# Cross-attention layer with layer norms and a block-quantised gated feed-forward

A Trainium2 kernel in raw Bass, and a series of changes to it. Each change is traced through the code, then its result is given.

The kernel software-pipelines over batches: while one batch runs attention in four head groups of thirteen key tiles, events for the next batch (loading, layer norm, projections) and for the previous one (output projection, feed-forward, store) are interleaved with it. SP issues the DMAs, PE the matmuls and transposes, ACT the PSUM copies, `Exp` and `Tanh`, DVE the reductions, normalisation and scaling, and Pool the BF16 splits, the rsqrt by `pow` and the rounding. Queries and keys are split into three BF16 parts and stacked on partitions, and three further rows carry the negated row maximum, so that one matmul gives the shifted scores. The PSUM tile `work` is shared in rounds that `work_filled` and `work_drained` count. Order between engines comes from semaphores, most of whose targets `count` derives from the batch and a per-batch number of increments.

## The inputs

The reference program's inputs, by name, type and shape:

~~~text
x: float32 [16, 512, 256]
ctx_768: float32 [16, 1601, 192]
L0_xattn_Wq: float32 [256, 256]
L0_xattn_Wk: float32 [192, 256]
L0_xattn_Wv: float32 [192, 256]
L0_xattn_Wo: float32 [256, 256]
L0_xattn_bo: float32 [256]
L0_ffn_w_gate: float32 [704, 256]
L0_ffn_w_up: float32 [704, 256]
L0_ffn_w_down: float32 [256, 704]
~~~

## The kernel

This version passes the check below. Parts that the changes do not touch are left out, as marked.

~~~python
from contextlib import ExitStack
import concourse.bass as bass
from concourse import mybir
F32 = mybir.dt.float32
BF16 = mybir.dt.bfloat16
I32 = mybir.dt.int32
ALU = mybir.AluOpType
ACT = mybir.ActivationFunctionType
AX_X = mybir.AxisListType.X
P = 128
HEADS, HEAD_DIM = 16, 16
PER_GROUP = 4
PHASES = HEADS // PER_GROUP
D = HEADS * HEAD_DIM
NQ = 512
QT = NQ // P
BLOCK = 16
LN_EPS = 1e-5
SCORE_SCALE = HEAD_DIM ** -0.5
STACK = [(0, 0), (0, 1), (0, 2), (1, 0), (1, 1), (2, 0)]
SROWS = len(STACK) * HEAD_DIM
SHIFT = 3
TINY = 1e-12
BELOW_TIE = 1.0 - 2.0 ** -22
ROUNDER = 1.5 * 2.0 ** 22
EXPONENT_BITS = 0x7F800000
PIECES = 4
PIECE_SLOTS = 10
# ... lines 29 to 31 left out
    def put(h, *event):
        at.setdefault(h, []).append(event)
# ... lines 34 to 96 left out
ROUNDS = {"heads_T", "out_proj", "xq_T", "gate_up", "h_T", "down", "heads_out", "maxima",
          "x_T", "ctx_T", "q_proj", "k_proj", "v_proj", "w_T", "bias"}
def build(nc, x, ctx_768, Wq, Wk, Wv, Wo, bo, w_gate, w_up, w_down, out):
    B = x.shape[0]
    NK, C = ctx_768.shape[1:]
    F = w_gate.shape[0]
    KEY_TILES = -(-NK // P)
    TAIL = NK - (KEY_TILES - 1) * P
    C1 = C - P
    FT = -(-F // P)
    FTAIL = F - (FT - 1) * P
    STEPS = PHASES * KEY_TILES
    HALF = 2 * KEY_TILES
    KW = NK + NK % 2
    V1 = HEAD_DIM + 1
    assert B % 2 == 0 and B >= 4 and D == 2 * P and KEY_TILES == 13 and FT == 6
    def key_rows(m):
        return P if m < KEY_TILES - 1 else TAIL
    def chunk(c):
        a = c * NQ
        return a, min(NQ, NK - a)
    CHUNKS = -(-NK // NQ)
    piece_at = [NK * c // PIECES for c in range(PIECES + 1)]
    NPIECE = PER_GROUP * QT * PIECES
    GW = 256
    gate_w = [min(GW, F - j * GW) for j in range(-(-F // GW))]
    EVENTS = {kind: events(kind, KEY_TILES, len(gate_w)) for kind in ("first", "middle", "last", "tail")}
    PROLOGUE = ([("load_x",), ("load_ctx", 0), ("load_ctx", 1), ("bias",), ("ln1_stats",), ("ln1_apply",),
# ... lines 125 to 129 left out
    EARLY = len(PROLOGUE) - 7
    def order(kind):
        if kind == "start":
            return PROLOGUE + [("maxima", 0)]
        return [e for h in sorted(EVENTS[kind]) for e in EVENTS[kind][h]]
    ROUND = {k: {e: n for n, e in enumerate(e for e in order(k) if e[0] in ROUNDS)}
             for k in ("start", "first", "middle", "last", "tail")}
    R_START, R_FIRST, R_BODY = (len(ROUND[k]) for k in ("start", "first", "middle"))
    assert R_START + R_FIRST >= R_BODY
    def count(batch, per, k):
        reg, n = batch
        return n * per + k if reg is None else reg * (2 * per) + (n * per + k)
    def later(batch, n):
        return batch[0], batch[1] + n
    def at_start(batch):
        return batch[0] is None and batch[1] == 0
    def index(batch):
        return count(batch, 1, 0)
    def rounds_before(kind, batch, event):
        n = ROUND[kind][event]
        if kind == "start":
            return n
        if kind == "first":
            return R_START + n
        extra = R_START + R_FIRST - R_BODY
        if kind == "tail":
            n += len(ROUND["last"])
            batch = later(batch, -1)
        return count(batch, R_BODY, extra + n)
    def rounds_until(kind, batch, event):
        n = rounds_before(kind, batch, event)
        return n + 1
    ctx = ExitStack()
    with ctx:
        def sb(name, shape, dt):
            return ctx.enter_context(nc.sbuf_tensor(name, shape, dt))
        def ps(name, shape, dt):
            return ctx.enter_context(nc.psum_tensor(name, shape, dt))
        def sem(name):
            return ctx.enter_context(nc.semaphore(name))
# ... lines 170 to 172 left out
        q_parts = sb("q_parts", [P, 2, 3, NQ], BF16)
        v_ones = sb("v_ones", [P, 2, KEY_TILES, HEADS, V1], F32)
        probs = sb("probs", [P, 2, PER_GROUP, NQ], F32)
        piece_max = sb("piece_max", [P, PER_GROUP * QT, PIECES], F32)
        neg_max = sb("neg_max", [P, PER_GROUP * QT], F32)
        neg_rest = sb("neg_rest", [P, PER_GROUP * QT], F32)
        neg_parts = sb("neg_parts", [P, P // (PER_GROUP * QT), PER_GROUP * QT], BF16)
        neg_rows = sb("neg_rows", [SHIFT * PER_GROUP * QT, P], BF16)
        group_out = sb("group_out", [P, NQ], F32)
        inv_sum = sb("inv_sum", [P, QT, PER_GROUP], F32)
        heads = sb("heads", [P, 2, QT, D], F32)
        wq_sb = sb("wq_sb", [P, 2, D], F32)
        wo_sb = sb("wo_sb", [P, 2, D], F32)
# ... lines 186 to 215 left out
        h_T = sb("h_T", [P, FT, P], F32)
        y = sb("y", [P, 2, D], F32)
        ident = sb("ident", [P, P], F32)
        ident16 = sb("ident16", [P, P], BF16)
        minus_half = sb("minus_half", [P, QT], F32)
        eps = sb("eps", [P, QT], F32)
        pause = sb("pause", [P, 1], F32)
        zeros = sb("zeros", [P, NQ], F32)
        piece_ps = ps("piece_ps", [P, 2, 512], F32)
        score_ps = ps("score_ps", [P, 2, 2, 512], F32)
        out_ps = ps("out_ps", [P, 512], F32)
        work = ps("work", [P, 512], F32)
        work_filled = sem("work_filled")
# ... lines 229 to 263 left out
        KSTACKED = 16 * len(STACK)
        block = ctx.enter_context(nc.Block())
        def run(eng, body):
            body("first", (None, 0))
            with eng.Fori(0, (B - 2) // 2) as i:
                body("middle", (i, 1))
                body("middle", (i, 2))
            body("last", (None, B - 1))
            body("tail", (None, B))
        def piece_range(m):
            if not 1 <= m <= PIECE_SLOTS:
                return 0, 0, 0
            a, b = NPIECE * (m - 1) // PIECE_SLOTS, NPIECE * m // PIECE_SLOTS
            return a, (a + b) // 2, b
        x_rows = x.rearrange("b (p t) d -> b p t d", t=QT)
        out_rows = out.rearrange("b (p t) d -> b p t d", t=QT)
        def resid_batch(kind, batch):
            return later(batch, -1)
        def w_view(i):
            if i < 6:
                return h[0:(P if i < FT - 1 else FTAIL), i % 2, 0:2 * D]
            return h[:, i % 2, :]
        @block.sync
        def _(sp):
            sp.dma_start(wq_sb[:], Wq.rearrange("(k p) n -> p k n", p=P)).then_inc(proj_loaded, 16)
            sp.dma_start(wo_sb[:], Wo.rearrange("(k p) n -> p k n", p=P)).then_inc(proj_loaded, 16)
            for dst, src in ((wk_sb, Wk), (wv_sb, Wv)):
                sp.dma_start(dst[:, 0, :], src[0:P, :]).then_inc(proj_loaded, 16)
                sp.dma_start(dst[P - C1:P, 1, :], src[P:C, :]).then_inc(proj_loaded, 16)
            sp.dma_start(bias_row[:], bo.rearrange("(a d) -> a d", a=1)).then_inc(proj_loaded, 16)
            def load_w(i):
                n = i % 2
                if i >= 2:
                    sp.wait_ge(work_filled, rounds_until("first", (None, 0), ("w_T", i - 2, 1 if i - 2 > 5 else 0)))
                if i < 6:
                    rows = P if i < FT - 1 else FTAIL
                    for u, w in enumerate((w_gate, w_up)):
                        sp.dma_start(h[0:rows, n, u * D:(u + 1) * D], w[i * P:i * P + rows, :]).then_inc(w_loaded[n], 16)
                else:
                    r = i - 6
                    sp.dma_start(h[:, n, :], w_down[r * P:(r + 1) * P, :]).then_inc(w_loaded[n], 16)
            def handle(kind, batch, event):
                nxt = (None, 0) if kind == "start" else later(batch, 1)
                name = event[0]
                if name == "load_x":
                    body_before_done(kind, batch, ("x_T", 1))
                    sp.dma_start(x_in[:], x_rows[index(nxt)]).then_inc(x_loaded, 16)
                elif name == "load_ctx":
                    c = event[1]
                    a, w = chunk(c)
                    if c >= 2:
                        sp.wait_ge(work_filled, rounds_until(kind, batch, ("ctx_T", c - 2, 1)))
                    else:
                        body_before_done(kind, batch, ("ctx_T", c + 2, 1))
# ... lines 318 to 325 left out
                elif name == "load_resid":
                    body_before_done(kind, batch, None)
                    sp.dma_start(resid[:], x_rows[index(resid_batch(kind, batch))]).then_inc(resid_loaded, 16)
                elif name == "stack":
                    g = event[1]
                    par = g % 2
                    of = nxt if g == 0 else batch
                    half, first = g // 2, g % 2 * PER_GROUP
                    if kind == "start":
                        parts_split(of, half)
                    if kind != "start" and (kind != "first" or g != 1):
                        done = g - 1 if g else PHASES - 1
                        sp.wait_ge(scores_ready, count(batch, 2 * STEPS, 2 * KEY_TILES * done))
                    for j in range(PER_GROUP):
                        rows = slice((first + j) * HEAD_DIM, (first + j + 1) * HEAD_DIM)
                        for n, (qp, kp) in enumerate(STACK):
                            to = slice(n * HEAD_DIM, (n + 1) * HEAD_DIM)
                            sp.dma_start(q_stack[to, par, j, :], q_parts[rows, half, qp, :]).then_inc(q_stacked[par][j], 16)
                            sp.dma_start(k_stack[to, par, j, 0:NK], k_parts[rows, half, kp, 0:NK]).then_inc(k_stacked[par][j], 16)
                elif name == "maxima":
                    g = event[1]
                    sp.wait_ge(work_drained, rounds_until(kind, batch, event))
                    for n in range(SHIFT):
                        r = PER_GROUP * QT
                        if n == 1 and g % 2 and (g == 1 or kind != "last"):
                            parts_split(*((batch, 1) if g == 1 else (nxt, 0)))
                        sp.dma_start(q_stack[SROWS + n:SROWS + n + 1, g % 2, :, :].rearrange("o j (t c) -> o (j t) c", c=P),
                                     neg_rows[n * r:(n + 1) * r, :]).then_inc(shift_loaded[g % 2], 16)
                elif name == "w_T" and event[1] + 2 < 8 and (event[1] < 6 or event[2] == 1):
                    load_w(event[1] + 2)
                elif name == "down":
                    t = event[1]
                    sp.wait_ge(work_drained, rounds_until(kind, batch, event))
                    sp.dma_start(out_rows[index(resid_batch(kind, batch)), :, t, :], y[:, t % 2, :]).then_inc(y_free[t % 2], 16)
            def parts_split(of, half):
                sp.wait_ge(split_step, count(of, 4 * (CHUNKS + 1), 2 * (CHUNKS + 1) * (half + 1)))
            def body_before_done(kind, batch, start_event):
                if kind == "first":
                    sp.wait_ge(work_filled, rounds_until("start", None, start_event))
                elif kind != "start":
                    sp.wait_ge(scores_ready, count(batch, 2 * STEPS, 0))
            for event in PROLOGUE + [("maxima", 0)]:
                handle("start", (None, -1), event)
            load_w(0)
            load_w(1)
            def body(kind, batch):
                for _, es in sorted(EVENTS[kind].items()):
                    for e in es:
                        handle(kind, batch, e)
            run(sp, body)
            for n in range(2):
                sp.wait_ge(y_free[n], 16 * (B * QT // 2 + 1))
        @block.tensor
        def _(pe):
            def open_round(kind, batch, event):
                n = rounds_before(kind, batch, event)
                if not (isinstance(n, int) and n == 0):
                    pe.wait_ge(work_drained, n)
            def handle(kind, batch, event):
                nxt = (None, 0) if kind == "start" else later(batch, 1)
# ... lines 386 to 394 left out
                elif name == "x_T":
                    k = event[1]
                    pe.wait_ge(ln1_step, count(nxt, 3, 3))
                    for t in range(QT):
                        last = pe.transpose(work[:, t * P:(t + 1) * P], x_in[:, t, k * P:(k + 1) * P], ident[:])
                elif name == "ctx_T":
                    c, part = event[1:]
                    pe.wait_ge(ctx_loaded[c % 2], count(nxt, 32, 16 * (c // 2 + 1)))
                    a, w = chunk(c)
                    lo = 0 if part == 0 else C - P
# ... lines 405 to 418 left out
                        r, a = key_rows(m), m * P
                        pe.matmul(work[0:r, u * D:(u + 1) * D], ctx_T[:, 0, a:a + r], wv_sb[:, 0, :], start=True, stop=False)
                        last = pe.matmul(work[0:r, u * D:(u + 1) * D], ctx_T[P - C1:P, 1, a:a + r], wv_sb[P - C1:P, 1, :], start=False, stop=True)
                elif name == "maxima":
                    g = event[1]
                    pe.wait_ge(shift_step, count(nxt if g == 0 else batch, 5 * PHASES, 5 * (g + 1)))
                    last = pe.transpose(work[:, 0:P // 2].bitcast(BF16), neg_parts[:].rearrange("p s r -> p (s r)"), ident16[:])
                elif name == "heads_out":
                    g = event[1]
                    pe.wait_ge(group_taken, count(old if g == PHASES - 1 else batch, PHASES, g + 1))
                    for t in range(QT):
                        last = pe.transpose(work[:, t * P:(t + 1) * P], group_out[:, t * P:(t + 1) * P], ident[:])
                elif name == "heads_T":
# ... lines 432 to 467 left out
                            last = pe.transpose(work[0:n, (c % 4) * P:(c % 4 + 1) * P], h[:, i % 2, c * P:c * P + n], ident[:])
                last.then_inc(work_filled, 1)
            def scores(batch, g, m):
                par, r, step = g % 2, key_rows(m), g * KEY_TILES + m
                if m == 0:
                    if g == 0 and at_start(batch):
                        pe.wait_ge(cleared, 3)
                    pe.wait_ge(shift_loaded[par], count(batch, 96, 48 * (g // 2 + 1)))
                for pair in range(2):
                    if not at_start(batch) or step:
                        pe.wait_ge(probs_ready, count(batch, 2 * STEPS, 2 * step - 1 + pair))
                    for u in range(2):
                        j = 2 * pair + u
                        last = pe.matmul(score_ps[0:r, pair, u, :], k_stack[:, par, j, m * P:m * P + r],
                                         q_stack[:, par, j, :], start=True, stop=True)
                    last.then_inc(scores_ready, 1)
            def weighted(batch, g, m):
                r, step = key_rows(m), g * KEY_TILES + m
                pe.wait_ge(probs_ready, count(batch, 2 * STEPS, 2 * step + 2))
                if m == 0:
                    if g or not at_start(batch):
                        pe.wait_ge(group_taken, count(batch, PHASES, g))
                for j in range(PER_GROUP):
                    last = pe.matmul(out_ps[32 * j:32 * j + V1, :], v_ones[0:r, batch[1] % 2, m, PER_GROUP * g + j, :],
                                     probs[0:r, step % 2, j, :], start=(m == 0), stop=(m == KEY_TILES - 1))
                last.then_inc(pv_done, 1)
            def pieces(batch, g, a, b):
                par = g % 2
                for n in range(a, b):
# ... lines 497 to 501 left out
                    if not at_start(batch) or at >= 2:
                        pe.wait_ge(pieces_max, count(batch, PHASES * NPIECE, at - 1))
                    lo, hi = piece_at[c], piece_at[c + 1]
                    pe.matmul(piece_ps[:, n % 2, 0:hi - lo], q_stack[0:SROWS, par, j, t * P:(t + 1) * P],
# ... lines 506 to 539 left out
        def _(act):
            def handle(kind, batch, event):
# ... lines 542 to 544 left out
                if name not in ROUNDS or name in ("out_proj", "down", "heads_out"):
                    return
                act.wait_ge(work_filled, rounds_until(kind, batch, event))
                if name == "bias":
                    act.copy(bias[:], work[:, 0:D]).then_inc(work_drained, 1)
                elif name == "x_T":
                    act.copy(x_T[:, event[1], :], work[:]).then_inc(work_drained, 1)
                elif name == "ctx_T":
                    c, part = event[1:]
                    a, w = chunk(c)
                    lo = 0 if part == 0 else P - C1
                    act.copy(ctx_T[lo:P, part, a:a + w], work[lo:P, 0:w]).then_inc(work_drained, 1)
                elif name == "q_proj":
                    act.copy(q_parts[:, event[1], 0, :], work[:]).then_inc(part0_ready, 1)
                elif name == "k_proj":
                    e, c = event[1:]
                    a, w = chunk(c)
                    act.copy(k_parts[:, e, 0, a:a + w], work[:, 0:w]).then_inc(part0_ready, 1)
                elif name == "v_proj":
                    m = 2 * event[1]
                    n = min(2, KEY_TILES - m)
                    r = key_rows(m)
                    if kind == "start" and m == 0:
                        act.wait_ge(const_ready, 9)
                    act.copy(v_ones[0:r, nxt[1] % 2, m:m + n, :, 0:HEAD_DIM],
                             work[0:r, 0:n * D].rearrange("p (m h d) -> p m h d", m=n, h=HEADS)).then_inc(work_drained, 1)
                elif name == "maxima":
                    n = SHIFT * PER_GROUP * QT
                    act.copy(neg_rows[:], work[0:n, 0:P // 2].bitcast(BF16)).then_inc(work_drained, 1)
                elif name == "heads_T":
                    act.copy(heads_T[:], work[:, 0:D].rearrange("p (k t) -> p k t", k=2)).then_inc(work_drained, 1)
                elif name == "xq_T":
                    act.copy(xq_T[:], work[:, 0:D].rearrange("p (k t) -> p k t", k=2)).then_inc(work_drained, 1)
                elif name == "gate_up":
                    w = gate_w[event[2]]
                    act.activation(tanh_g[:, 0:w], work[:, 0:w], ACT.Tanh, scale=0.5).then_inc(tanh_ready, 1)
                elif name in ("h_T", "w_T"):
                    i, part = event[1:]
                    if name == "w_T" and i < 6:
                        rows = P if i < FT - 1 else FTAIL
                        act.copy(wgu_T[:, :, :, i * P:i * P + rows].rearrange("p k u r -> p u k r"),
                                 work[:].rearrange("p (u k r) -> p u k r", u=2, k=2)[:, :, :, 0:rows]).then_inc(work_drained, 1)
                        return
                    to = h_T[:, :, :] if name == "h_T" else wd_T[:, :, (i - 6) * P:(i - 5) * P]
                    if part == 0:
                        act.copy(to[:, 0:4, :], work[:].rearrange("p (c t) -> p c t", c=4)).then_inc(work_drained, 1)
                    else:
                        act.copy(to[:, 4, :], work[:, 0:P])
                        act.copy(to[0:FTAIL, 5, :], work[0:FTAIL, P:2 * P]).then_inc(work_drained, 1)
            def exp(batch, g, m):
                r, step = key_rows(m), g * KEY_TILES + m
                for pair in range(2):
                    act.wait_ge(scores_ready, count(batch, 2 * STEPS, 2 * step + pair + 1))
                    if pair == 0 and (not at_start(batch) or step >= 2):
                        act.wait_ge(pv_done, count(batch, STEPS, step - 1))
                    act.activation(probs[0:r, step % 2, 2 * pair:2 * pair + 2, :], score_ps[0:r, pair, :, :],
                                   ACT.Exp, scale=SCORE_SCALE).then_inc(probs_ready, 1)
            def take_group(batch, g):
                act.wait_ge(pv_done, count(batch, STEPS, KEY_TILES * (g + 1)))
                act.copy(group_out[:], out_ps[:]).then_inc(group_taken, 1)
# ... lines 605 to 625 left out
        def fp4_blocks(ap):
            return ap.rearrange("p (n k) -> p n k", k=BLOCK)
        def over_block(ap, n):
            return ap.rearrange("p (n o) -> p n o", o=1).broadcast_to([ap.shape[0], n, BLOCK])
        @block.vector
        def _(dve):
            def fp4_max(src, small, done, base):
                amax, scale, inv = (small[:, i, :] for i in range(3))
                dve.tensor_reduce(amax, fp4_blocks(src), AX_X, ALU.max, apply_absolute_value=True).then_inc(done, 1)
                dve.wait_ge(done, base(1))
                dve.tensor_scalar(scale, amax, 1.0 / 6.0, TINY, ALU.mult, ALU.max).then_inc(done, 1)
                dve.wait_ge(done, base(2))
                dve.reciprocal(amax, scale).then_inc(done, 1)
                dve.wait_ge(done, base(3))
                dve.tensor_scalar(inv, amax, BELOW_TIE, None, ALU.mult).then_inc(done, 1)
            def fp4_scale(src, small, done, base):
                dve.wait_ge(done, base(4))
                n = src.shape[1] // BLOCK
                dve.tensor_tensor(fp4_blocks(src), fp4_blocks(src), over_block(small[:, 2, :], n), ALU.mult).then_inc(done, 1)
            def fp4_grid(src, grid, done, base):
                dve.wait_ge(done, base(5))
                dve.tensor_scalar(grid.bitcast(I32), src.bitcast(I32), EXPONENT_BITS, None, ALU.bitwise_and).then_inc(done, 1)
                dve.wait_ge(done, base(6))
                dve.tensor_scalar(grid, grid, 1.0, ROUNDER, ALU.max, ALU.mult).then_inc(done, 1)
            def handle(kind, batch, event):
                nxt = (None, 0) if kind == "start" else later(batch, 1)
# ... lines 652 to 654 left out
                if name == "ln1_stats":
                    dve.wait_ge(x_loaded, count(nxt, 16, 16))
                    for t in range(QT):
                        last = dve.bn_stats(stats[:, t, :], x_in[:, t, :])
                    last.then_inc(ln1_step, 1)
                    dve.wait_ge(ln1_step, count(nxt, 3, 1))
                    dve.memset(pause[:], 0.0)
                    for t in range(QT):
                        last = dve.bn_aggr(mean_var[:, t, :], stats[:, t, :])
                    last.then_inc(ln1_step, 1)
                elif name == "ln1_apply":
                    dve.wait_ge(ln1_rstd, count(nxt, 2, 2))
                    for t in range(QT):
                        last = dve.tensor_scalar(x_in[:, t, :], x_in[:, t, :], mean_var[:, t, 0:1], rstd[:, t:t + 1],
                                                 ALU.subtract, ALU.mult)
                    last.then_inc(ln1_step, 1)
                elif name in ("q_proj", "k_proj"):
# ... lines 672 to 674 left out
                    else:
                        n, (a, w), parts = (CHUNKS + 1) * half + 1 + event[2], chunk(event[2]), k_parts
                    dve.wait_ge(part0_ready, count(nxt, 2 * (CHUNKS + 1), n + 1))
                    if not (kind == "start" and n < 2):
                        dve.wait_ge(split_step, count(nxt, 4 * (CHUNKS + 1), 2 * n - 2))
                    dve.tensor_tensor(rest[:, n % 2, 0:w], work[:, 0:w], parts[:, half, 0, a:a + w],
                                      ALU.subtract).then_inc(work_drained, 1)
                elif name == "maxima":
                    g = event[1]
                    of = nxt if g == 0 else batch
                    step = (lambda k: count(of, 5 * PHASES, 5 * g + k))
                    dve.wait_ge(pieces_max, count(of, PHASES * NPIECE, NPIECE * (g + 1)))
                    dve.tensor_reduce(neg_max[:], piece_max[:], AX_X, ALU.max, negate=True).then_inc(shift_step, 1)
                    dve.wait_ge(shift_step, step(1))
                    dve.tensor_copy(neg_parts[:, 0, :], neg_max[:]).then_inc(shift_step, 1)
                    dve.wait_ge(shift_step, step(2))
                    dve.tensor_tensor(neg_rest[:], neg_max[:], neg_parts[:, 0, :], ALU.subtract).then_inc(shift_step, 1)
                    dve.wait_ge(shift_step, step(3))
                    dve.tensor_copy(neg_parts[:, 1, :], neg_rest[:]).then_inc(shift_step, 1)
                    dve.wait_ge(shift_step, step(4))
                    dve.tensor_tensor(neg_parts[:, 2, :], neg_rest[:], neg_parts[:, 1, :], ALU.subtract).then_inc(shift_step, 1)
                elif name == "heads_out":
                    g = event[1]
# ... lines 698 to 700 left out
                    dve.reciprocal(inv_sum[:], v[:, :, :, HEAD_DIM]).then_inc(inv_ready, 1)
                    dve.wait_ge(inv_ready, count(of, PHASES, g + 1))
                    w = PER_GROUP * HEAD_DIM
                    to = heads[:, of[1] % 2, :, g * w:(g + 1) * w].rearrange("p t (j c) -> p t j c", j=PER_GROUP)
                    dve.tensor_tensor(to, v[:, :, :, 0:HEAD_DIM],
                                      inv_sum[:].rearrange("p t (j o) -> p t j o", o=1).broadcast_to([P, QT, PER_GROUP, HEAD_DIM]),
                                      ALU.mult).then_inc(work_drained, 1)
                elif name == "out_proj":
                    t = event[1]
                    filled()
                    dve.wait_ge(resid_ready, count(old, 1, 1))
                    dve.tensor_tensor(x1[:, t, :], work[:, 0:D], resid[:, t, :], ALU.add).then_inc(work_drained, 1)
                    dve.wait_ge(work_drained, rounds_until(kind, batch, event))
                    dve.bn_stats(stats2[:], x1[:, t, :]).then_inc(ln2_step, 1)
                    dve.wait_ge(ln2_step, count(old, 3 * QT, 3 * t + 1))
                    dve.memset(pause[:], 0.0)
                    dve.bn_aggr(mean_var2[:], stats2[:]).then_inc(ln2_step, 1)
                elif name == "ln2_apply":
                    t = event[1]
                    dve.wait_ge(ln2_rstd, count(old, 2 * QT, 2 * (t + 1)))
                    dve.tensor_scalar(xq[:], x1[:, t, :], mean_var2[:, 0:1], rstd2[:], ALU.subtract, ALU.mult).then_inc(ln2_step, 1)
                    dve.wait_ge(ln2_step, count(old, 3 * QT, 3 * t + 3))
                    fp4_max(xq[:], xq_small, xq_step, lambda k: count(old, 7 * QT, 7 * t + k))
# ... lines 724 to 727 left out
                elif name == "gate_up":
# ... lines 729 to 731 left out
                    dve.scalar_tensor_tensor(out=silu_g[:, 0:w], in0=tanh_g[:, 0:w], scalar=1.0, in1=work[:, 0:w],
                                             op0=ALU.add, op1=ALU.mult).then_inc(silu_step, 1)
                    dve.wait_ge(silu_step, count(old, n * QT, n * t + j + 1))
                    dve.scalar_tensor_tensor(out=h[:, t % 2, j * GW:j * GW + w], in0=silu_g[:, 0:w], scalar=0.5,
                                             in1=work[:, GW:GW + w], op0=ALU.mult, op1=ALU.mult).then_inc(work_drained, 1)
                elif name in ("h_max", "h_scale", "h_grid"):
                    t = event[1]
                    base = (lambda k: count(old, 7 * QT, 7 * t + k))
                    src = h[:, t % 2, :]
                    if name == "h_max":
                        dve.wait_ge(work_drained, rounds_until(kind, batch, ("gate_up", t, len(gate_w) - 1)))
                        fp4_max(src, h_small, h_step, base)
                    elif name == "h_scale":
# ... lines 745 to 762 left out
                elif name == "down":
                    t = event[1]
                    filled()
                    dve.wait_ge(y_free[t % 2], count(old, 32, 16 * (t // 2 + 1)))
                    dve.tensor_tensor(y[:, t % 2, :], work[:, 0:D], x1[:, t, :], ALU.add).then_inc(work_drained, 1)
            def reduce_pieces(batch, g, a, b):
                for n in range(a, b):
                    c = n % PIECES
                    dve.wait_ge(pieces_ready, count(batch, PHASES * NPIECE, g * NPIECE + n + 1))
                    dve.tensor_reduce(piece_max[:, n // PIECES, c:c + 1], piece_ps[:, n % 2, 0:piece_at[c + 1] - piece_at[c]],
                                      AX_X, ALU.max).then_inc(pieces_max, 1)
            dve.memset(out_ps[:], 0.0).then_inc(cleared, 1)
            dve.memset(neg_parts[:], 0.0).then_inc(cleared, 1)
            dve.memset(k_stack[SROWS:SROWS + SHIFT, :, :, :], 1.0).then_inc(cleared, 1)
            for n in range(2):
                dve.memset(y[:, n, :], 0.0).then_inc(y_free[n], 16)
            for n, event in enumerate(PROLOGUE):
                handle("start", (None, -1), event)
                if n >= EARLY:
# ... lines 782 to 805 left out
        def _(pool):
            pool.memset(ident[:], 0.0).then_inc(const_ready, 1)
            pool.memset(ident16[:], 0.0).then_inc(const_ready, 1)
            pool.memset(v_ones[:, :, :, :, HEAD_DIM:V1], 1.0).then_inc(const_ready, 1)
            pool.memset(minus_half[:], -0.5).then_inc(const_ready, 1)
            pool.memset(ones_row[:], 1.0).then_inc(const_ready, 1)
            pool.memset(eps[:], LN_EPS).then_inc(const_ready, 1)
            pool.memset(zeros[:], 0.0).then_inc(const_ready, 1)
            pool.wait_ge(const_ready, 7)
            for m in (ident, ident16):
                pool.affine_select(out=m[:], in_=m[:], compare_op=ALU.not_equal, fill=1.0, base=0,
                                   pattern=[[-1, P]], channel_multiplier=1).then_inc(const_ready, 1)
            def fp4_round(src, grid, scale, ready, total, done, base):
                pool.wait_ge(ready, total)
                pool.tensor_tensor(src, src, grid, ALU.add).then_inc(done, 1)
                pool.wait_ge(done, base(1))
                pool.tensor_tensor(src, src, grid, ALU.subtract).then_inc(done, 1)
                pool.wait_ge(done, base(2))
                n = src.shape[1] // BLOCK
                pool.tensor_tensor(fp4_blocks(src), fp4_blocks(src), over_block(scale, n), ALU.mult).then_inc(done, 1)
            def handle(kind, batch, event):
                nxt = (None, 0) if kind == "start" else later(batch, 1)
                old = later(batch, -1)
                name = event[0]
                if name == "ln1_stats":
                    pool.wait_ge(ln1_step, count(nxt, 3, 2))
                    pool.tensor_tensor(rstd[:], mean_var[:, :, 1], eps[:], ALU.add).then_inc(ln1_rstd, 1)
                    pool.wait_ge(ln1_rstd, count(nxt, 2, 1))
                    pool.tensor_tensor(rstd[:], rstd[:], minus_half[:], ALU.pow).then_inc(ln1_rstd, 1)
                elif name in ("q_proj", "k_proj"):
                    half = event[1]
                    if name == "q_proj":
                        n, a, w, parts = (CHUNKS + 1) * half, 0, NQ, q_parts
                    else:
                        n, (a, w), parts = (CHUNKS + 1) * half + 1 + event[2], chunk(event[2]), k_parts
                    pool.wait_ge(work_drained, rounds_until(kind, batch, event))
                    pool.tensor_tensor(parts[:, half, 1, a:a + w], rest[:, n % 2, 0:w], zeros[:, 0:w], ALU.add).then_inc(split_step, 1)
                    pool.wait_ge(split_step, count(nxt, 4 * (CHUNKS + 1), 2 * n + 1))
                    pool.tensor_tensor(parts[:, half, 2, a:a + w], rest[:, n % 2, 0:w], parts[:, half, 1, a:a + w],
                                       ALU.subtract).then_inc(split_step, 1)
                elif name == "load_resid":
                    pool.wait_ge(resid_loaded, count(old, 16, 16))
                    pool.tensor_tensor(resid[:], resid[:], bias[:].rearrange("p (o d) -> p o d", o=1).broadcast_to([P, QT, D]),
                                       ALU.add).then_inc(resid_ready, 1)
                elif name == "out_proj":
                    t = event[1]
                    pool.wait_ge(ln2_step, count(old, 3 * QT, 3 * t + 2))
                    pool.tensor_tensor(rstd2[:], mean_var2[:, 1:2], eps[:, 0:1], ALU.add).then_inc(ln2_rstd, 1)
                    pool.wait_ge(ln2_rstd, count(old, 2 * QT, 2 * t + 1))
                    pool.tensor_tensor(rstd2[:], rstd2[:], minus_half[:, 0:1], ALU.pow).then_inc(ln2_rstd, 1)
                elif name == "xq_scale":
                    t = event[1]
                    fp4_round(xq[:], xq_grid[:], xq_small[:, 1, :], xq_step, count(old, 7 * QT, 7 * (t + 1)),
                              xq_round, lambda k: count(old, 3 * QT, 3 * t + k))
# ... lines 860 to 871 left out
            def body(kind, batch):
                for _, es in sorted(EVENTS[kind].items()):
                    for e in es:
                        handle(kind, batch, e)
            run(pool, body)
_INS = ["x", "ctx_768", "L0_xattn_Wq", "L0_xattn_Wk", "L0_xattn_Wv", "L0_xattn_Wo", "L0_xattn_bo",
        "L0_ffn_w_gate", "L0_ffn_w_up", "L0_ffn_w_down"]
def kernel(**inputs):
# ... lines 880 to 885 left out
    for name in _INS:
        a = _np.ascontiguousarray(inputs[name])
        arrays[f"in_{name}"] = a
        args.append(nc.dram_tensor(f"in_{name}", a.shape, _mybir.dt.from_np(a.dtype), kind="ExternalInput").ap())
    out = nc.dram_tensor("out_0", arrays["in_x"].shape, _mybir.dt.float32, kind="ExternalOutput").ap()
# ... lines 891 to 894 left out
~~~

## The check

Each version is built for the chip and then run in the instruction-level simulator with its race detector on. The run must end, and the outputs must be finite and agree with the reference within bounds. A version can fail by a data race (a PSUM bank conflict among them), a semaphore race, a deadlock, NaN or inf, wrong values, a read of memory that it has not written, or a refusal by the build. The simulator fills memory that was never written with NaN and refuses most reads of bytes that still belong to an earlier tile.

## Change 1, to the kernel above

This one passes the check and is taken as given; a later change starts from it.

~~~diff
--- before.py
+++ after.py
@@ -331,11 +331,11 @@
                     par = g % 2
                     of = nxt if g == 0 else batch
                     half, first = g // 2, g % 2 * PER_GROUP
-                    if kind == "start":
-                        parts_split(of, half)
+                    done = g - 1 if g else PHASES - 1
+                    scores_done = sp.snap(count(batch, 2 * STEPS, 2 * KEY_TILES * done))
+                    sp.wait_ge(split_step, count(of, 4 * (CHUNKS + 1), 2 * (CHUNKS + 1) * (half + 1)))
                     if kind != "start" and (kind != "first" or g != 1):
-                        done = g - 1 if g else PHASES - 1
-                        sp.wait_ge(scores_ready, count(batch, 2 * STEPS, 2 * KEY_TILES * done))
+                        sp.wait_ge(scores_ready, scores_done)
                     for j in range(PER_GROUP):
                         rows = slice((first + j) * HEAD_DIM, (first + j + 1) * HEAD_DIM)
                         for n, (qp, kp) in enumerate(STACK):
@@ -347,8 +347,6 @@
                     sp.wait_ge(work_drained, rounds_until(kind, batch, event))
                     for n in range(SHIFT):
                         r = PER_GROUP * QT
-                        if n == 1 and g % 2 and (g == 1 or kind != "last"):
-                            parts_split(*((batch, 1) if g == 1 else (nxt, 0)))
                         sp.dma_start(q_stack[SROWS + n:SROWS + n + 1, g % 2, :, :].rearrange("o j (t c) -> o (j t) c", c=P),
                                      neg_rows[n * r:(n + 1) * r, :]).then_inc(shift_loaded[g % 2], 16)
                 elif name == "w_T" and event[1] + 2 < 8 and (event[1] < 6 or event[2] == 1):
@@ -357,8 +355,6 @@
                     t = event[1]
                     sp.wait_ge(work_drained, rounds_until(kind, batch, event))
                     sp.dma_start(out_rows[index(resid_batch(kind, batch)), :, t, :], y[:, t % 2, :]).then_inc(y_free[t % 2], 16)
-            def parts_split(of, half):
-                sp.wait_ge(split_step, count(of, 4 * (CHUNKS + 1), 2 * (CHUNKS + 1) * (half + 1)))
             def body_before_done(kind, batch, start_event):
                 if kind == "first":
                     sp.wait_ge(work_filled, rounds_until("start", None, start_event))
~~~

## Change 2, on top of change 1

~~~diff
--- before.py
+++ after.py
@@ -654,7 +654,7 @@
                         last = dve.bn_stats(stats[:, t, :], x_in[:, t, :])
                     last.then_inc(ln1_step, 1)
                     dve.wait_ge(ln1_step, count(nxt, 3, 1))
-                    dve.memset(pause[:], 0.0)
+                    dve.memset(mean_var[:], 0.0)
                     for t in range(QT):
                         last = dve.bn_aggr(mean_var[:, t, :], stats[:, t, :])
                     last.then_inc(ln1_step, 1)
~~~

In ln1_stats, the DVE memset between the ln1_step wait and the bn_aggr loop now clears mean_var instead of pause. Two things are to be checked: whether the memset's write to mean_var is ordered before the bn_aggr writes to the same bytes, and whether every earlier read of mean_var, on DVE and on Pool, has finished before the memset starts.

In `ln1_stats` DVE issues four `bn_stats`, the last with `.then_inc(ln1_step, 1)`. The line `dve.wait_ge(ln1_step, count(nxt, 3, 1))` waits for 1 in the first batch and so covers those four. Then come `dve.memset(mean_var[:], 0.0)`, which has no increment, and `dve.bn_aggr(mean_var[:, t, :], stats[:, t, :])`, which has no wait before it. Both write `mean_var[:, 0, :]` at t = 0. The Trainium skill's page on VectorE calls the DRAIN between DVE ops a start-to-start gap and not a data-visibility fence, so adjacency on the queue does not replace a wait. The two writes are unordered.

For the earlier reads, `ln1_step` gains three per batch, the third from the last `ln1_apply` instruction. The memset of batch n waits for 3n + 1, so the reads by `ln1_apply` of batch n - 1 are done. That `ln1_apply` had waited for `ln1_rstd` at 2n, so Pool's read of `mean_var[:, :, 1]` is done too. This place holds. The race is between the first batch's memset and the first `bn_aggr` on `mean_var`.

Verdict: it fails with a data race.

Result: the version failed with a data race.

~~~text
RaceCondition: Single-core race (core 0)
WRITE(mean_var) without proper synchronization with prior op WRITE(mean_var) which is DVE instruction #10, but this WRITE is only synchronized with DVE instructions through #9.
Prior Instruction I-11316 : DVE Memset wait:S[ln1_step]>=1 out=[dt.float32@mean_var_set:[[8, 128], [1, 8]]] mode=Const constant=0 
Current Instruction I-11317 : DVE BNStatsAggregate out=[dt.float32@mean_var_set:[[8, 128], [1, 2]]] in=[dt.float32@stats_set:[[24, 128], [1, 6]]] 
~~~

## Change 3, to the kernel above

~~~diff
--- before.py
+++ after.py
@@ -658,7 +658,7 @@
                         last = dve.bn_stats(stats[:, t, :], x_in[:, t, :])
                     last.then_inc(ln1_step, 1)
                     dve.wait_ge(ln1_step, count(nxt, 3, 1))
-                    dve.memset(pause[:], 0.0)
+                    dve.memset(mean_var[:], 0.0)
                     for t in range(QT):
                         last = dve.bn_aggr(mean_var[:, t, :], stats[:, t, :])
                     last.then_inc(ln1_step, 1)
~~~

The memset that DVE issues in ln1_stats ahead of bn_aggr now has mean_var as its target where it had pause. Two things are to be checked: whether the previous batch's readers of mean_var are finished when the memset writes it, and whether the memset and the bn_aggr instructions, which write the same buffer, are ordered as the check requires.

Two engines read `mean_var`: Pool in `pool.tensor_tensor(rstd[:], mean_var[:, :, 1], eps[:], ALU.add)` and DVE in `ln1_apply`. Each batch adds three to `ln1_step`, from the last `bn_stats`, the last `bn_aggr` and the last `ln1_apply` instruction. Before the memset of batch n stands `dve.wait_ge(ln1_step, count(nxt, 3, 1))`, a wait for 3n + 1. That value needs the `ln1_apply` increment of batch n - 1, and that instruction came behind `dve.wait_ge(ln1_rstd, count(nxt, 2, 2))`, which needs both Pool steps. The old readers are finished, and the first batch has none.

The memset writes all of `mean_var`, and its line carries no `.then_inc`. The next DVE instruction is `bn_aggr` for t = 0, which writes `mean_var[:, 0, :]` with no `wait_ge` of its own. The only wait nearby stands ahead of the memset and proves completion only up to the last `bn_stats`. With `pause` as the target the two instructions shared no bytes. Now they write the same ones with no semaphore between them, which the race detector reports on `mean_var` in the first `ln1_stats`.

Verdict: it fails with a data race.

Result: the version failed with a data race.

~~~text
RaceCondition: Single-core race (core 0)
WRITE(mean_var) without proper synchronization with prior op WRITE(mean_var) which is DVE instruction #10, but this WRITE is only synchronized with DVE instructions through #9.
Prior Instruction I-11306 : DVE Memset wait:S[ln1_step]>=1 out=[dt.float32@mean_var_set:[[8, 128], [1, 8]]] mode=Const constant=0 
Current Instruction I-11307 : DVE BNStatsAggregate out=[dt.float32@mean_var_set:[[8, 128], [1, 2]]] in=[dt.float32@stats_set:[[24, 128], [1, 6]]] 
~~~

## Change 4, to the kernel above

~~~diff
--- before.py
+++ after.py
@@ -289,7 +289,7 @@
             sp.dma_start(wo_sb[:], Wo.rearrange("(k p) n -> p k n", p=P)).then_inc(proj_loaded, 16)
             for dst, src in ((wk_sb, Wk), (wv_sb, Wv)):
                 sp.dma_start(dst[:, 0, :], src[0:P, :]).then_inc(proj_loaded, 16)
-                sp.dma_start(dst[P - C1:P, 1, :], src[P:C, :]).then_inc(proj_loaded, 16)
+                sp.dma_start(dst[0:C1, 1, :], src[P:C, :]).then_inc(proj_loaded, 16)
             sp.dma_start(bias_row[:], bo.rearrange("(a d) -> a d", a=1)).then_inc(proj_loaded, 16)
             def load_w(i):
                 n = i % 2
@@ -331,8 +331,7 @@
                     par = g % 2
                     of = nxt if g == 0 else batch
                     half, first = g // 2, g % 2 * PER_GROUP
-                    if kind == "start":
-                        parts_split(of, half)
+                    sp.wait_ge(split_step, count(of, 4 * (CHUNKS + 1), 2 * (CHUNKS + 1) * (half + 1)))
                     if kind != "start" and (kind != "first" or g != 1):
                         done = g - 1 if g else PHASES - 1
                         sp.wait_ge(scores_ready, count(batch, 2 * STEPS, 2 * KEY_TILES * done))
~~~

The change loads the last C1 rows of Wk and Wv into partitions 0:C1 of wk_sb and wv_sb, and makes every stack event wait on split_step. Two things are to be checked: whether the partitions that the projection matmuls read from wk_sb and wv_sb are those the DMAs write, and whether each stack event's split_step target can be reached while SP waits.

SP's loop over `wk_sb` and `wv_sb` now fills slot 1 at `dst[0:C1, 1, :]`. C1 is C - P, and the offset `P - C1` in the readers serves a C1 below P. `v_proj` reads `wv_sb[P - C1:P, 1, :]` against `ctx_T[P - C1:P, 1, a:a + r]`. The K projection contracts the same `ctx_T`, whose second part ACT writes only from `lo` = P - C1 up to P. The Trainium skill's page on TensorE takes a matmul's row position from where both operands start, so `wk_sb` is also needed up to partition 127. The new DMA stops at partition C1 - 1. Partition 127 of `wk_sb[:, 1, :]` is read and never written, and `wv_sb` has the same hole.

Thirteen key tiles make CHUNKS 4, so each half has five projections with two Pool increments each, and the first stack target is 10. In the start pass `parts_split(of, half)` waited for that same value. The ten include the K chunks of half 0, so PE has to read `wk_sb` before SP can pass even its first stack wait. The unwritten read comes first.

Verdict: it reads memory that it has not written, or goes out of bounds.

Result: the version read memory that it had not written, or went out of bounds.

~~~text
RuntimeError: Attempt to read data for sbuf tensor wk_sb (id: 22) accessed memory that's uninitialized
~~~

## Change 5, to the kernel above

~~~diff
--- before.py
+++ after.py
@@ -829,7 +829,7 @@
                 name = event[0]
                 if name == "ln1_stats":
                     pool.wait_ge(ln1_step, count(nxt, 3, 2))
-                    pool.tensor_tensor(rstd[:], mean_var[:, :, 1], eps[:], ALU.add).then_inc(ln1_rstd, 1)
+                    pool.tensor_scalar(rstd[:], mean_var[:, :, 1], LN_EPS, 1.0, ALU.add, ALU.mult).then_inc(ln1_rstd, 1)
                     pool.wait_ge(ln1_rstd, count(nxt, 2, 1))
                     pool.tensor_tensor(rstd[:], rstd[:], minus_half[:], ALU.pow).then_inc(ln1_rstd, 1)
                 elif name in ("q_proj", "k_proj"):
@@ -839,7 +839,7 @@
                     else:
                         n, (a, w), parts = (CHUNKS + 1) * half + 1 + event[2], chunk(event[2]), k_parts
                     pool.wait_ge(work_drained, rounds_until(kind, batch, event))
-                    pool.tensor_tensor(parts[:, half, 1, a:a + w], rest[:, n % 2, 0:w], zeros[:, 0:w], ALU.add).then_inc(split_step, 1)
+                    pool.tensor_copy(parts[:, half, 1, a:a + w], rest[:, n % 2, 0:w]).then_inc(split_step, 1)
                     pool.wait_ge(split_step, count(nxt, 4 * (CHUNKS + 1), 2 * n + 1))
                     pool.tensor_tensor(parts[:, half, 2, a:a + w], rest[:, n % 2, 0:w], parts[:, half, 1, a:a + w],
                                        ALU.subtract).then_inc(split_step, 1)
@@ -850,7 +850,7 @@
                 elif name == "out_proj":
                     t = event[1]
                     pool.wait_ge(ln2_step, count(old, 3 * QT, 3 * t + 2))
-                    pool.tensor_tensor(rstd2[:], mean_var2[:, 1:2], eps[:, 0:1], ALU.add).then_inc(ln2_rstd, 1)
+                    pool.tensor_scalar(rstd2[:], mean_var2[:, 1:2], LN_EPS, 1.0, ALU.add, ALU.mult).then_inc(ln2_rstd, 1)
                     pool.wait_ge(ln2_rstd, count(old, 2 * QT, 2 * t + 1))
                     pool.tensor_tensor(rstd2[:], rstd2[:], minus_half[:, 0:1], ALU.pow).then_inc(ln2_rstd, 1)
                 elif name == "xq_scale":
~~~

On Pool, the additions of eps become tensor_scalar instructions with LN_EPS as an immediate, and the addition of zeros that writes the second split part becomes a tensor_copy. Two things are to be checked: whether tensor_copy rounds rest into the BF16 part as the later subtraction needs, and whether tensor_scalar leaves variance plus LN_EPS in rstd and rstd2 before the pow.

Pool's copy reads `rest[:, n % 2, 0:w]` and writes `parts[:, half, 1, a:a + w]`; `q_parts` is declared BF16. Adding `zeros` left the value unchanged and converted it on the write, which a copy does too; DVE already relies on such a conversion in `dve.tensor_copy(neg_parts[:, 0, :], neg_max[:])`. The copy keeps `.then_inc(split_step, 1)`, and the subtraction waits for 2n + 1 and reads back the stored part. The third part is therefore what the stored value left over. CHUNKS is 4, so ten splits of two increments still make the 20 per batch in `4 * (CHUNKS + 1)`.

The new `tensor_scalar` applies `ALU.add` with LN_EPS, then `ALU.mult` with 1.0, in the operand order of `dve.tensor_scalar(scale, amax, 1.0 / 6.0, TINY, ALU.mult, ALU.max)`. `eps` held LN_EPS in every element, so `rstd` and `rstd2` receive variance plus LN_EPS, and multiplying by 1.0 keeps it. The increments of `ln1_rstd` and `ln2_rstd` stay, so each `pow` still waits for its input. The memsets of `eps` and `zeros` remain, so `const_ready` still reaches 9.

Verdict: it passes the check.

Result: the version passed the check.
